# A change to a kernel

A Trainium2 kernel in raw Bass. Each change is traced through the code before it is run; then its result is given, and at the end why.

## The inputs

From the reference program:

~~~python
kernel_name = 'mk_sandwich_d2_jaxref_r8_ec12b3'
~~~

The reference program's inputs, by name, type and shape:

~~~text
L0_attn_x: float32 [4, 512, 256]
L0_attn_rms_w: float32 [256]
L0_attn_wq: float32 [256, 256]
L0_attn_bq: float32 [256]
L0_attn_wk: float32 [256, 256]
L0_attn_bk: float32 [256]
L0_attn_wv: float32 [256, 256]
L0_attn_bv: float32 [256]
L0_attn_wo: float32 [256, 256]
L0_attn_bo: float32 [256]
L0_ffn_Wg: float32 [256, 8]
L0_ffn_w1: float32 [8, 256, 1024]
L0_ffn_w2: float32 [8, 1024, 256]
L1_attn_W_qkv: float32 [768, 256]
L1_attn_W_proj: float32 [256, 256]
L1_ffn_gate_w: float32 [8, 256]
L1_ffn_w_gate: float32 [8, 128, 256]
L1_ffn_w_up: float32 [8, 128, 256]
L1_ffn_w_down: float32 [8, 256, 128]
L1_ffn_sh_gate: float32 [256, 256]
L1_ffn_sh_up: float32 [256, 256]
L1_ffn_sh_down: float32 [256, 256]
L1_ffn_se_gate_w: float32 [1, 256]
~~~

## The kernel

This version passes the check below. Parts that the changes do not touch are left out, as marked.

~~~python
from contextlib import ExitStack
import numpy as np
import concourse.bass as bass
from concourse import mybir
F32 = mybir.dt.float32
BF16 = mybir.dt.bfloat16
F32R = mybir.dt.float32r
I32 = mybir.dt.int32
U32 = mybir.dt.uint32
ALU = mybir.AluOpType
ACT = mybir.ActivationFunctionType
AX_X = mybir.AxisListType.X
P = 128
BATCH, SEQ, D = 4, 512, 256
HEADS, HD = 16, 16
KC = D // P
TPB = SEQ // P
TILES = BATCH * TPB
# ... lines 19 to 23 left out
EPS = 1e-5
# ... lines 25 to 32 left out
HB = E1 + 2
# ... lines 34 to 36 left out
class Joining:
    def __init__(self, nc, ctx, keep, tag, then_stats=True, shift=None):
        self.nc, self.keep, self.then_stats, self.shift = nc, keep, then_stats, shift
        sb = lambda n, shape: ctx.enter_context(nc.sbuf_tensor(f"{tag}_{n}", shape, F32))
        sem = lambda n: ctx.enter_context(nc.semaphore(f"{tag}_{n}"))
# ... lines 42 to 45 left out
        self.gate, self.minus_half = keep["gate"], keep["minus_half"]
# ... lines 47 to 66 left out
    def normalise_tile(self, dve, k, n0, i):
        sub = self.keep["sub"]
# ... lines 69 to 86 left out
    def add(self, dve, k, n0):
        x, sub = self.keep["x"], self.keep["sub"]
# ... lines 89 to 97 left out
    def all_on_vector(self, dve, k, n0):
        for i in range(TPB):
            self.stats_of(self.keep["sub"], n0, i)
        self.sub_variance(dve, k)
        for i in range(TPB):
            self.normalise_tile(dve, k, n0, i)
        self.add(dve, k, n0)
        if self.then_stats:
            for i in range(TPB):
                self.stats_of(self.keep["x"], n0, i)
            self.x_variance(dve, k, n0)
    def sub_root(self, pool, gate, k):
        held(pool, gate, self.var_ready, k * self.VARS + 1)
        self.nc.gpsimd.tensor_tensor(self.inv[:, :], self.var_eps[:, 0, :],
                                     self.minus_half[:, :].to_broadcast([P, TPB]), ALU.pow)\
            .then_inc(self.root_ready, 1)
# ... lines 114 to 189 left out
    last = BATCH - 1
# ... lines 191 to 213 left out
        T, at = start[name]
# ... lines 215 to 218 left out
def attention_phase(nc, keep, w, layer, route, w1=None, w2=None, early=None, stacks=None, wide=None):
# ... lines 220 to 229 left out
    x, sub, mean, rstd, rin = keep["x"], keep["sub"], keep["mean"], keep["rstd"], keep["rin"]
    ident, identb, mask_q, minus_half = keep["ident"], keep["identb"], keep["mask_q"], keep["minus_half"]
# ... lines 232 to 235 left out
    with ExitStack() as ctx:
        def sb(name, shape, dt=F32):
            return ctx.enter_context(nc.sbuf_tensor(f"a{layer}_{name}", shape, dt))
        def psum(name, shape, dt=F32):
            return ctx.enter_context(nc.psum_tensor(f"a{layer}_{name}", shape, dt))
        def sem(name):
            held_sems.append(nc.alloc_semaphore(name=f"a{layer}_{name}"))
            return held_sems[-1]
# ... lines 244 to 246 left out
        identr = sb("identr", [P, P], F32R)
        if rope:
            w_qk, w_v, w_o, w_g, rms_w = early["qk"], early["v"], early["o"], early["g"], early["rms_w"]
            bias, bias_v, bias_o, rot = early["bias"], early["bias_v"], early["bias_o"], (early["rot1"], early["rot2"])
# ... lines 251 to 253 left out
        y_t = sb("y_t", [P, KC, SEQ])
# ... lines 255 to 282 left out
        sub_var, x_var, sub_root, x_root = sem("sub_var"), sem("x_var"), sem("sub_root"), sem("x_root")
# ... lines 284 to 299 left out
            before, ones = sb("before", [P, P], BF16), sb("ones", [P, P], BF16)
# ... lines 301 to 408 left out
        def _(pool):
# ... lines 410 to 438 left out
            def join(b, i):
# ... lines 440 to 512 left out
            for T in range(STEPS + 2):
                b, g = divmod(T, GROUPS)
                for s in range(MAXES):
# ... lines 516 to 553 left out
                    if wide and g == 2 and s in (4, 6) and b < BATCH:
                        n = s // 2 - 2
                        pool.wait_ge(wide_hi, b * len(wide) + n + 1)
                        nc.gpsimd.tensor_tensor(wide_cols(wide[n][2], b), wide_raw[n][:, :, :],
                                                wide_cols(wide[n][1], b).bitcast(F32), ALU.subtract).then_inc(wide_lo, 1)
# ... lines 559 to 569 left out
        def _(act):
            def y_evac(b, c):
                name = ("yt", b, c)
                filled(act, name)
                if rope:
                    nc.scalar.mul(y_t[:, c, :], bank(name)[:, :], rms_w[:, c:c + 1]).then_inc(free(name), 1)
                else:
                    nc.scalar.copy(y_t[:, c, :], bank(name)[:, :]).then_inc(free(name), 1)
            def buffer_free(b, j):
                need(act, pieces_out[j % 2], 32 * (b * PT // 2 + j // 2))
            def upper(b, which):
                act.wait_ge(turned, b * 2 + which + 1)
                buffer_free(b, which)
                nc.scalar.copy(hi[which][:, :], part[which][:, 0, :]).then_inc(hi_done, 1)
            def upper_evac(b, j):
# ... lines 585 to 587 left out
                nc.scalar.copy(hi[at % 2][:, :], bank(name)[:, :]).then_inc(hi_done, 1)
# ... lines 589 to 595 left out
            def less_evac(t, n):
                name = ("nm", t, n)
                filled(act, name)
                nc.scalar.copy(q_less[:, n, :], bank(name)[:, :]).then_inc(free(name), 1)
            def o_evac(b, c):
                name = ("ot", b, c)
                filled(act, name)
                if rope:
                    nc.scalar.activation(o_t[:, c, :], bank(name)[:, :], ACT.Identity,
                                         bias=bias_v[:, c:c + 1]).then_inc(free(name), 1)
                else:
                    nc.scalar.copy(o_t[:, c, :], bank(name)[:, :]).then_inc(free(name), 1)
            def out_evac(b, half):
                name = ("out", b, half)
                filled(act, name)
                n = b * TPB + 2 * half
                nc.scalar.copy(sub[:, n:n + 2, :], bank(name)[:, :].rearrange("p (i d) -> p i d", i=2))\
                    .then_inc(free(name), 1)
            def route_evac(b, c):
# ... lines 615 to 618 left out
                nc.scalar.copy(ry_t[:, c, :], bank(name)[:, :]).then_inc(free(name), 1)
# ... lines 620 to 651 left out
            def clear_stack(i):
                nc.scalar.copy(k_st[i][:, :, :], level(0, k_st[i][:, :, :])).then_inc(cleared_rows, 1)
                nc.scalar.copy(q_st[i][:, :, :], level(0, q_st[i][:, :, :])).then_inc(q_zeroed, 1)
                act.wait_ge(cleared_rows, i + 1)
                for h in range(HPG):
                    base = h % PER_TILE * SLOT
                    rows = k_st[i][base:base + SLOT, h, :]
                    nc.scalar.copy(rows, keep["level"][base:base + SLOT, 1:2].to_broadcast([SLOT, SEQ])).then_inc(ones_in, 1)
            if not rope:
                clear_stack(0)
                nc.scalar.copy(nm[:, :, :, :], level(0, nm[:, :, :, :])).then_inc(v_zeroed, 1)
                for b in range(2):
                    for i in range(TPB):
                        nc.scalar.copy(v[:, b, i, :, HD:VW], level(0, v[:, b, i, :, HD:VW])).then_inc(v_zeroed, 1)
# ... lines 666 to 690 left out
            for T in range(STEPS + 2):
                b, g = divmod(T, GROUPS)
                for s in range(MAXES):
# ... lines 694 to 706 left out
                    if s == 6 and 0 <= T - 2 < STEPS:
# ... lines 708 to 710 left out
                        nc.scalar.copy(pv_sb[:, :], ps_pv[:, :]).then_inc(pv_copied, 1)
# ... lines 712 to 715 left out
                    if rope and (T, s) in ((10, 5), (10, 8), (11, 5), (11, 9)):
# ... lines 717 to 719 left out
                        nc.scalar.copy(w1["hi"][cols], w1["raw"][cols]).then_inc(first_hi, 1)
# ... lines 721 to 725 left out
                    if wide and g == 1 and s in (3, 6) and b < BATCH:
                        n = s // 3 - 1
                        act.wait_ge(wide_in, 32 * (b + 1))
                        nc.scalar.copy(wide_cols(wide[n][1], b), wide_raw[n][:, :, :]).then_inc(wide_hi, 1)
# ... lines 730 to 920 left out
        def _(dve):
            def first_rows():
                for i in range(TPB):
                    nc.vector.tensor_scalar(tile(sub, i), tile(x, i), mean[:, i:i + 1], (rin if rope else rstd)[:, i:i + 1],
                                            ALU.subtract, ALU.mult).then_inc(y_first, 1)
            def small_constants():
                nc.vector.tensor_copy(identr[:, :], ident[:, :]).then_inc(identr_ready, 1)
# ... lines 928 to 930 left out
            def rotate(b, j):
# ... lines 932 to 935 left out
                nc.vector.scalar_tensor_tensor(part[j // 2][:, j % 2, :], bank(name)[:, :], bias[:, j:j + 1],
                                               rot[j % 2][:, :], ALU.add, ALU.mult).then_inc(free(name), 1)
                dve.wait_ge(free(name), FILL[name][1] + 1)
                dve.sem_inc(rotated, 1)
            def turn_first():
                dve.wait_ge(rotated, 4)
                dve.wait_ge(turned, 1)
                nc.vector.tensor_tensor(part[1][:, 0, :], part[1][:, 0, :], part[1][:, 1, :], ALU.add).then_inc(turned, 1)
            def lower_first():
                dve.wait_ge(hi_done, 2)
                dve.wait_ge(pieces, 1)
                nc.vector.tensor_tensor(lo[1][:, :], part[1][:, 0, :], hi[1][:, :].bitcast(F32),
                                        ALU.subtract).then_inc(pieces, 1)
            def lower_evac(b, j):
                name, at = ("pr", b, j), ORDER.index(j)
                dve.wait_ge(hi_done, b * PT + at + 1)
                nc.vector.tensor_tensor(lo[at % 2][:, :], bank(name)[:, :], hi[at % 2][:, :].bitcast(F32),
                                        ALU.subtract).then_inc(free(name), 1)
# ... lines 954 to 960 left out
            def unit_max(t, k):
# ... lines 962 to 964 left out
                if k < 8:
# ... lines 966 to 969 left out
                    nc.vector.tensor_tensor_reduce(masked_s[n % 2][:, 0:wd], ps[:, 0:wd], mask_f[:, SEQ - wd:SEQ], -1.0,
                                                   -NEG, ALU.add, ALU.min, nmax[:, t % 2, i, h:h + 1]).then_inc(a_free, 1)
# ... lines 972 to 995 left out
            def o_norm(t):
# ... lines 997 to 1002 left out
                nc.vector.tensor_tensor(
                    sub[:, b * TPB:(b + 1) * TPB, g * HPG * HD:(g + 1) * HPG * HD].rearrange("p i (h d) -> p i h d", d=HD),
                    ps[:, :, :, 0:HD],
                    rsum[:, :, :].unsqueeze(3).to_broadcast([P, TPB, HPG, HD]), ALU.mult).then_inc(free(name), 1)
            def out_evac(b, half):
                name = ("out", b, half)
                n = b * TPB + 2 * half
                filled(dve, name)
                dve.wait_ge(resid_ready, 2 * b + half + 1)
                nc.vector.tensor_tensor(sub[:, n:n + 2, :], bank(name)[:, :].rearrange("p (i d) -> p i d", i=2),
                                        resid[b % 2][:, 2 * half:2 * half + 2, :], ALU.add).then_inc(free(name), 1)
# ... lines 1014 to 1018 left out
            def variance(which, b):
# ... lines 1020 to 1026 left out
                nc.vector.tensor_scalar(var_eps[:, which, :], moments[:, which, :, 1], EPS, None,
                                        ALU.add).then_inc((sub_var, x_var)[which], 1)
            def ln_join(b, i):
                n = b * TPB + i
                if i == 0:
                    dve.wait_ge(sub_root, b + 1)
                nc.vector.scalar_tensor_tensor(tile(x, n), tile(sub, n), inv[:, i:i + 1], tile(x, n), ALU.mult,
                                               ALU.add).then_inc(joined, 1)
# ... lines 1035 to 1039 left out
            def route_rows(b, i):
# ... lines 1041 to 1043 left out
                nc.vector.tensor_scalar(tile(sub, n), tile(x, n), mean[:, n:n + 1], rstd[:, n:n + 1], ALU.subtract,
                                        ALU.mult).then_inc(ry_ready, 1)
# ... lines 1046 to 1060 left out
            def choose_at(b):
                at = slice(b * TPB, (b + 1) * TPB)
                peak = top[:, at, 0:1]
                nc.vector.tensor_tensor(ex_in[:, at, 0:E0], logits[:, at, :], peak.to_broadcast([P, TPB, E0]),
                                        ALU.subtract).then_inc(to_exp, 1)
                nc.vector.tensor_tensor(ex_in[:, at, E0:E0 + 2], top[:, at, 0:2], peak.to_broadcast([P, TPB, 2]),
                                        ALU.subtract).then_inc(to_exp, 1)
# ... lines 1068 to 1083 left out
            def place(b):
# ... lines 1085 to 1097 left out
                nc.vector.tensor_tensor(put_at[:, :, at], far[:, :, at], slot[:, :, at], ALU.add).then_inc(slots_ready, 1)
# ... lines 1099 to 1109 left out
            def first_variance():
# ... lines 1111 to 1121 left out
                nc.vector.tensor_scalar(n_var[:, at], n_moments[:, at, 1], EPS, None, ALU.add).then_inc(n_var_ready, 1)
                nc.vector.tensor_copy(mean[:, at], n_moments[:, at, 0])
            def first_square():
                at = slice(TPB, TILES)
                dve.wait_ge(n_root, 1)
                nc.vector.tensor_tensor(n_sq[:, at], n_moments[:, at, 1], rstd[:, at], ALU.mult).then_inc(n_chain, 1)
                dve.wait_ge(n_chain, 3)
                nc.vector.tensor_tensor(n_sq[:, at], n_sq[:, at], rstd[:, at], ALU.mult).then_inc(n_chain, 1)
                dve.wait_ge(n_chain, 4)
                nc.vector.tensor_scalar(n_var[:, at], n_sq[:, at], EPS, None, ALU.add).then_inc(n_var_ready, 1)
            def first_scale():
                at = slice(TPB, TILES)
                dve.wait_ge(n_root, 2)
                nc.vector.tensor_tensor(rin[:, at], rin[:, at], rstd[:, at], ALU.mult).then_inc(n_chain, 1)
            def combine_sum(b, i):
                n = b * TPB + i
                dve.wait_ge(gathered[n % DEEP], 32 * (n // DEEP + 1))
                nc.vector.tensor_scalar(rows2[n % DEEP][:, 0, :], rows2[n % DEEP][:, 0, :], gates[:, 0, n:n + 1], None,
                                        ALU.mult).then_inc(scaled_done, 1)
                dve.wait_ge(scaled_done, n + 1)
                nc.vector.scalar_tensor_tensor(tile(sub, n), rows2[n % DEEP][:, 1, :], gates[:, 1, n:n + 1],
                                               rows2[n % DEEP][:, 0, :], ALU.mult, ALU.add).then_inc(summed, 1)
                dve.wait_ge(summed, n + 1)
                nc.vector.bn_stats(c_stats[:, i, :], tile(sub, n)).then_inc(c_stats_done[0], 1)
            def combine_variance(which, b):
# ... lines 1147 to 1153 left out
                nc.vector.tensor_scalar(c_var[:, which, :], c_moments[:, which, :, 1], EPS, None,
                                        ALU.add).then_inc(c_var_ready[which], 1)
            def combine_join(b, i):
# ... lines 1157 to 1159 left out
                nc.vector.scalar_tensor_tensor(tile(x, n), tile(sub, n), c_inv[:, i:i + 1], tile(x, n), ALU.mult,
                                               ALU.add).then_inc(c_joined, 1)
                if i == TPB - 1:
                    nc.vector.tensor_tensor(shift[:, b * TPB:(b + 1) * TPB], c_moments[:, 0, :, 0], c_inv[:, :], ALU.mult)
            def combine_stats(b, i):
                dve.wait_ge(c_joined, b * TPB + i + 1)
                nc.vector.bn_stats(c_stats[:, i, :], tile(x, b * TPB + i)).then_inc(c_stats_done[1], 1)
# ... lines 1167 to 1302 left out
            else:
                dve.wait_ge(x_root, 1)
                for i in range(TPB):
                    nc.vector.tensor_scalar(tile(sub, i), tile(x, i), mean[:, i:i + 1], rstd[:, i:i + 1], ALU.subtract,
                                            ALU.mult).then_inc(y_first, 1)
# ... lines 1308 to 1310 left out
def setup_phase(nc, keep, x_in, early, stacks, w):
    x, ident, identb = keep["x"], keep["ident"], keep["identb"]
    with ExitStack() as ctx:
# ... lines 1314 to 1331 left out
        def _(act):
            act.wait_ge(built, 3)
            nc.scalar.activation(keep["first"][:, :], keep["minus_half"][:, :], ACT.Exp).then_inc(keep["table_in"], 1)
            act.wait_ge(keep["table_in"], 1)
            for i in (0, 2):
                act.wait_ge(rows_zeroed[i], 1)
                for h in range(HPG):
                    rows = slice(h * 32, h * 32 + 32)
                    nc.scalar.copy(k_st[i][rows, h, :], keep["level"][rows, 1:2].to_broadcast([32, SEQ])).then_inc(ones_put, 1)
# ... lines 1341 to 1353 left out
        def _(pool):
            nc.gpsimd.memset(keep["minus_half"][:, :], -0.5).then_inc(built, 1)
# ... lines 1356 to 1359 left out
            nc.gpsimd.memset(keep["sub"][:, TILES - CLEAR:TILES, :], 0.0).then_inc(built, 1)
# ... lines 1361 to 1368 left out
def norm_phase(nc, keep):
    x, mean, rstd, rin = keep["x"], keep["mean"], keep["rstd"], keep["rin"]
    lo, hi = 0, TPB
    with ExitStack() as ctx:
        def sb(n, shape, dt=F32):
            return ctx.enter_context(nc.sbuf_tensor(f"norm_{n}", shape, dt))
        def sem(n):
            return ctx.enter_context(nc.semaphore(f"norm_{n}"))
# ... lines 1377 to 1379 left out
        minus_half = keep["minus_half"]
# ... lines 1381 to 1383 left out
        def _(pool):
            for r, out in enumerate((rstd, rin)):
                pool.wait_ge(var_ready, r + 1)
                nc.gpsimd.tensor_tensor(out[:, lo:hi], var_eps[:, :], minus_half[:, :].to_broadcast([P, TPB]),
                                        ALU.pow).then_inc(root_ready, 1)
        @block.vector
        def _(dve):
# ... lines 1391 to 1403 left out
            nc.vector.tensor_scalar(var_eps[:, :], moments[:, :, 1], EPS, None, ALU.add).then_inc(var_ready, 1)
# ... lines 1405 to 1408 left out
            nc.vector.tensor_scalar(var_eps[:, :], mean_sq[:, :], EPS, None, ALU.add).then_inc(var_ready, 1)
            dve.wait_ge(root_ready, 2)
            after(nc.vector.tensor_tensor(rin[:, lo:hi], rin[:, lo:hi], rstd[:, lo:hi], ALU.mult))
def keep_all(nc, ctx):
    def sb(name, shape, dt=F32):
        return ctx.enter_context(nc.sbuf_tensor(f"kept_{name}", shape, dt))
    return {"x": sb("x", [P, XT, D]), "sub": sb("sub", [P, XT, D]), "mean": sb("mean", [P, XT]),
# ... lines 1416 to 1418 left out
            "gate": ctx.enter_context(nc.semaphore("gate"))}
# ... lines 1420 to 1430 left out
def expert_phase(nc, keep, w, w1, w2):
    ident = keep["ident"]
    PAIR = 2
    HALF = CAP // 2
    U_FILLS, T_FILLS, O_FILLS = 2 * FC, -(-KC * CT // 4), -(-CT // 2)
    U_BANKS, T_BANKS, O_BANKS = 4, 2, 2
    W2_AT = 5
    with ExitStack() as ctx:
        def sb(n, shape, dt=F32):
            return ctx.enter_context(nc.sbuf_tensor(f"exp_{n}", shape, dt))
        def sem(n):
            return ctx.enter_context(nc.semaphore(f"exp_{n}"))
        def banks(n, count):
            return [ctx.enter_context(nc.psum_tensor(f"exp_ps_{n}{i}", [P, SEQ], F32)) for i in range(count)]
# ... lines 1445 to 1448 left out
        ps_u, ps_t, ps_o = banks("u", U_BANKS), banks("t", T_BANKS), banks("o", O_BANKS)
        rows_in, stored = [[sem(f"{n}{i}") for i in range(PAIR)] for n in ("rows_in", "stored")]
        w1_in, w2_in = sem("w1_in"), sem("w2_in")
        u_full, u_hi, u_free = sem("u_full"), sem("u_hi"), sem("u_free")
        t_full, t_hi, t_free = sem("t_full"), sem("t_hi"), sem("t_free")
# ... lines 1454 to 1456 left out
        gate = keep["gate"]
# ... lines 1458 to 1469 left out
        def store(sp, it, p):
            held(sp, gate, o_free, fills(it, p, O_FILLS, O_FILLS + O_BANKS))
            sp.dma_start(results[bass.ds((it * PAIR + p) * CAP, CAP), :].rearrange(
                "(p t) d -> p (t d)", t=CT), out[p][:, :]).then_inc(stored[p], 16)
        block = ctx.enter_context(nc.Block())
        @block.sync
        def _(sp):
            for p in range(PAIR):
                sp.sem_inc(stored[p], 16)
# ... lines 1479 to 1500 left out
            for n in range(O_FILLS):
                cols = slice(n * SEQ, min((n + 1) * SEQ, CT * D))
                sp.wait_ge(o_free, E0 * O_FILLS - O_FILLS + n + 1 + O_BANKS)
                sp.dma_start(results[(E0 - 1) * CAP:E0 * CAP, :].rearrange("(p t) d -> p (t d)", t=CT)[:, cols],
                             out[PAIR - 1][:, cols]).then_inc(stored[PAIR - 1], 16)
            sp.wait_ge(stored[0], 16 * (E0 // PAIR + 1))
            sp.wait_ge(stored[PAIR - 1], 16 * (E0 // PAIR + O_FILLS))
        @block.gpsimd
        def _(pool):
            pool.sem_inc(w1_ready, 1)
            def lower(of, hi_ready, count, ready):
                held(pool, gate, hi_ready, count)
                nc.gpsimd.tensor_tensor(of["lo"][:, :, :], of["raw"][:, :, :], of["hi"][:, :, :].bitcast(F32),
                                        ALU.subtract).then_inc(ready, 1)
# ... lines 1515 to 1519 left out
        def _(act):
            def t_upper(it, p, n):
                src, dst = t_block(n)
                act.wait_ge(t_full, fills(it, p, T_FILLS, n + 1))
                nc.scalar.copy(x_t[0][:, dst], ps_t[(p * T_FILLS + n) % T_BANKS][:, src]).then_inc(t_hi, 1)
            def upper(of, loaded, count, ready):
                act.wait_ge(loaded, count)
                nc.scalar.copy(of["hi"][:, :, :], of["raw"][:, :, :]).then_inc(ready, 1)
# ... lines 1528 to 1543 left out
        def _(dve):
            dve.sem_inc(u_free, U_BANKS)
            dve.sem_inc(t_free, T_BANKS)
            dve.sem_inc(o_free, O_BANKS)
            def t_lower(it, p, n):
                src, dst = t_block(n)
                dve.wait_ge(t_hi, fills(it, p, T_FILLS, n + 1))
                nc.vector.tensor_tensor(x_t[1][:, dst], ps_t[(p * T_FILLS + n) % T_BANKS][:, src],
                                        x_t[0][:, dst].bitcast(F32), ALU.subtract).then_inc(t_free, 1)
            def out_copy(it, p, n):
                width = min(SEQ, CT * D - n * SEQ)
                dve.wait_ge(o_full, fills(it, p, O_FILLS, n + 1))
                if n == 0:
                    dve.wait_ge(stored[p], it * 16 + 16)
# ... lines 1558 to 1561 left out
            with dve.Fori(0, E0 // PAIR) as it:
                for p in range(PAIR):
                    for n in range(U_FILLS):
                        f, half = divmod(n, 2)
                        cols = slice(half * HALF, (half + 1) * HALF)
                        dve.wait_ge(u_hi, fills(it, p, U_FILLS, n + 1))
                        nc.vector.scalar_tensor_tensor(h[1][:, f, cols], ps_u[n % U_BANKS][:, 0:HALF], 0.0,
                                                       h[0][:, f, cols].bitcast(F32), ALU.max,
                                                       ALU.subtract).then_inc(u_free, 1)
# ... lines 1571 to 1577 left out
        def _(pe):
            def transposes(it, p, fill):
                pe.wait_ge(t_free, fills(it, p, T_FILLS, fill + 1))
                bank = ps_t[(p * T_FILLS + fill) % T_BANKS]
                for n in range(4 * fill, min(4 * fill + 4, KC * CT)):
                    c, t = divmod(n, CT)
                    last = nc.tensor.transpose(bank[:, n % 4 * P:(n % 4 + 1) * P],
                                               rows[p % PAIR][:, t, c * P:(c + 1) * P], ident[:, :])
# ... lines 1586 to 1598 left out
            def outputs(it, p, t):
# ... lines 1600 to 1604 left out
                for f in range(FC):
                    if t == 0:
                        pe.wait_ge(u_free, fills(it, p, U_FILLS, U_BANKS + 2 * f + 1))
                    for n, (i, j) in enumerate(PASSES):
                        last = nc.tensor.matmul(bank[:, t % 2 * D:(t % 2 + 1) * D], h[i][:, f, t * P:(t + 1) * P],
# ... lines 1610 to 1616 left out
            with pe.Fori(0, E0 // PAIR) as it:
                for p in range(PAIR):
                    pe.wait_ge(t_free, fills(it, p, T_FILLS, T_FILLS + T_BANKS))
# ... lines 1620 to 1628 left out
def dense_phase(nc, keep, w, wide, out):
    x, sub, mean, rstd, ident = keep["x"], keep["sub"], keep["mean"], keep["rstd"], keep["ident"]
    NE = E1 + 1
    NR = NE + NE % 2
    LO_AT = 16
    BLOCKS = BATCH * HB
    H_BUFS = 4
    DOWN_LAG = 3
    with ExitStack() as ctx:
        def sb(n, shape, dt=F32):
            return ctx.enter_context(nc.sbuf_tensor(f"dense_{n}", shape, dt))
        def psum(n, shape, dt=F32):
            return ctx.enter_context(nc.psum_tensor(f"dense_{n}", shape, dt))
        def sem(n):
            return ctx.enter_context(nc.semaphore(f"dense_{n}"))
# ... lines 1644 to 1646 left out
        w_r, w_r_raw = pair("w_r", [P, KC, NR]), sb("w_r_raw", [P, KC, NR])
        w_down, w_down_raw = pair("w_down", [P, HB, D]), sb("w_down_raw", [P, HB, D])
        y_t = pair("y_t", [P, 2, KC, SEQ])
# ... lines 1650 to 1656 left out
        select, identr = sb("select", [P, NE, P], F32R), sb("identr", [P, P], F32R)
        gated, product, mixed = [[sb(f"{n}{i}", [P, SEQ]) for i in range(2)] for n in ("gated", "product", "mixed")]
        h = pair("h", [P, H_BUFS, SEQ])
        ps_g, ps_u, ps_x, ps_t = [psum(f"ps_{n}", [P, SEQ]) for n in "guxt"]
        ps_d = [[psum(f"ps_d{i}{j}", [P, SEQ]) for j in range(2)] for i in range(2)]
        w_in, down_in, consts, r_ready = sem("w_in"), sem("down_in"), sem("consts"), sem("r_ready")
        parts_clear, selects = sem("parts_clear"), sem("selects")
        down_hi, down_lo = sem("down_hi"), sem("down_lo")
        y_ready, y_hi, t_full, t_free = sem("y_ready"), sem("y_hi"), sem("t_full"), sem("t_free")
        chain, diff_ready, two_ready, mix_ready = sem("chain"), sem("diff_ready"), sem("two_ready"), sem("mix_ready")
        g_full, silu_done, u_full, product_done = sem("g_full"), sem("silu_done"), sem("u_full"), sem("product_done")
        x_full, mixed_done, h_hi, h_lo = sem("x_full"), sem("mixed_done"), sem("h_hi"), sem("h_lo")
        down_done, out_done, stored, gate = sem("down_done"), sem("out_done"), sem("stored"), keep["gate"]
        shift_sum, shift_ready = sb("shift_sum", [P, TILES]), sem("shift_ready")
# ... lines 1671 to 1686 stand in the diff
                           allow_small_or_imprecise_dtypes=True).then_inc(consts, 1)
            nc.gpsimd.memset(mix_parts[:, :, :].bitcast(F32), 0.0).then_inc(parts_clear, 1)
            nc.gpsimd.tensor_tensor(select[:, :, :], ident[:, 0:NE].unsqueeze(2).to_broadcast([P, NE, P]),
                                    ident[:, LO_AT:LO_AT + NE].unsqueeze(2).to_broadcast([P, NE, P]),
                                    ALU.add).then_inc(selects, 1)
            for m in range(BLOCKS + 1):
                b, n = divmod(m, HB)
                if m < HB:
                    pool.wait_ge(down_hi, n + 1)
                    nc.gpsimd.tensor_tensor(w_down[1][:, n, :], w_down_raw[:, n, :], w_down[0][:, n, :].bitcast(F32),
                                            ALU.subtract).then_inc(down_lo, 1)
                if m > 0:
                    pool.wait_ge(h_hi, m)
                    nc.gpsimd.tensor_tensor(h[1][:, (m - 1) % H_BUFS, :], mixed[(m - 1) % 2][:, :],
                                            h[0][:, (m - 1) % H_BUFS, :].bitcast(F32), ALU.subtract).then_inc(h_lo, 1)
                if n in (0, 1) and b + 1 < BATCH:
                    for i in range(2 * n, 2 * n + 2):
                        at = (b + 1) * TPB + i
                        nc.gpsimd.tensor_scalar(sub[:, at, :], x[:, at, :], mean[:, at:at + 1], rstd[:, at:at + 1],
                                                ALU.subtract, ALU.mult).then_inc(y_ready, 1)
                if m == 4:
                    late.sub_root(pool, gate, 0)
                if m == 9:
# ... lines 1710 to 1723 stand in the diff
                nc.scalar.activation(mix[:, :, E1], scores[:, :, E1], ACT.Sigmoid).then_inc(two_ready, 1)
            def mix_evac(b):
                act.wait_ge(t_full, b * 4 + 4)
                nc.scalar.copy(mix_t[:, b % 2, :], ps_t[:, :]).then_inc(t_free, 1)
            def out_evac(b, j):
                act.wait_ge(down_done, (b + 1) * HB)
                nc.scalar.copy(sub[:, b * TPB + 2 * j:b * TPB + 2 * j + 2, :],
                               ps_d[b % 2][j][:, :].rearrange("p (i d) -> p i d", i=2)).then_inc(out_done, 1)
            for c in range(KC):
                y_upper(0, c)
            for m in range(BLOCKS + 1):
                b, n = divmod(m, HB)
                if m < BLOCKS:
# ... lines 1737 to 1740 left out
                if m < HB:
                    act.wait_ge(down_in, 16)
                    nc.scalar.copy(w_down[0][:, n, :], w_down_raw[:, n, :]).then_inc(down_hi, 1)
# ... lines 1744 to 1747 left out
                if m > 0:
                    act.wait_ge(mixed_done, m)
                    if m > H_BUFS:
                        act.wait_ge(down_done, m - H_BUFS)
                    nc.scalar.copy(h[0][:, (m - 1) % H_BUFS, :], mixed[(m - 1) % 2][:, :]).then_inc(h_hi, 1)
                if n in (2, 3) and b + 1 < BATCH:
                    y_upper(b + 1, n - 2)
                if n in (3, 4) and 0 < b < BATCH:
                    out_evac(b - 1, n - 3)
                if n == 6 and b + 1 < BATCH:
# ... lines 1758 to 1765 stand in the diff
                for n, (i, j) in enumerate(PASSES):
                    last = nc.tensor.matmul(out, lhs(i), rhs(j), start=(first and n == 0),
                                            stop=(final and n == len(PASSES) - 1), skip_group_check=True)
                return last
# ... lines 1770 to 1779 stand in the diff
                pe.wait_ge(t_free, b * 4 + 2)
                if b == 0:
                    pe.wait_ge(r_ready, 2)
                for i in range(TPB):
                    for c in range(KC):
                        last = exact(ps_t[:, i * NR:(i + 1) * NR], lambda m: y_t[m][:, b % 2, c, i * P:(i + 1) * P],
                                     lambda m: w_r[m][:, c, :], c == 0, c == KC - 1)
                last.then_inc(t_full, 1)
            def mix_transposes(b):
                pe.wait_ge(t_free, b * 4 + 3)
                pe.wait_ge(mix_ready, b + 1)
                for i in range(TPB):
                    last = nc.tensor.matmul(ps_t[:, i * P:(i + 1) * P], mix_parts[:, i, :], identr[:, :], start=True,
                                            stop=True, skip_group_check=True)
# ... lines 1794 to 1804 stand in the diff
                if m > 0:
                    pe.wait_ge(product_done, m)
                for c in range(KC):
                    last = exact(ps_u[:, :], lambda k: w_up[k][:, c, n * H1:(n + 1) * H1],
                                 lambda k: y_t[k][:, b % 2, c, :], c == 0, c == KC - 1)
                last.then_inc(u_full, 1)
            def spread(m):
                b, n = divmod(m, HB)
                if n == 0:
                    pe.wait_ge(t_free, b * 4 + 4)
                if m == 0:
                    pe.wait_ge(selects, 1)
                else:
                    pe.wait_ge(mixed_done, m)
                nc.tensor.matmul(ps_x[:, :], select[:, min(n, E1), :], mix_t[:, b % 2, :], start=True,
                                 stop=True).then_inc(x_full, 1)
            def down(m):
                b, n = divmod(m, HB)
                if b == 0:
                    pe.wait_ge(down_lo, n + 1)
                if n == 0 and b > 1:
                    pe.wait_ge(out_done, (b - 1) * 2)
                pe.wait_ge(h_lo, m + 1)
                for i in range(TPB):
# ... lines 1829 to 1845 stand in the diff
                if b + 1 < BATCH:
                    if n in (2, 3):
                        transposes(b + 1, n - 2)
                    if n == 5:
                        score(b + 1)
                    if n == 8:
                        mix_transposes(b + 1)
        @block.vector
        def _(dve):
# ... lines 1855 to 1868 stand in the diff
                dve.wait_ge(chain, b * CHAIN_N + c)
            def choose(b):
                dve.wait_ge(t_full, b * 4 + 3)
                nc.vector.tensor_copy(scores[:, :, :], ps_t[:, 0:TPB * NR].rearrange("p (i e) -> p i e", e=NR)[:, :, 0:NE])\
                    .then_inc(t_free, 1)
                dve.wait_ge(t_free, b * 4 + 3)
                for i in range(TPB):
                    last = nc.vector.max(top[:, i, :], scores[:, i, 0:E1])
                after(last, b, 1)
                for i in range(TPB):
                    last = nc.vector.max_index(top_at[:, i, :], top[:, i, :], scores[:, i, 0:E1])
                nc.vector.tensor_tensor(diff[:, 0, :], top[:, :, 0], top[:, :, 1], ALU.subtract)
                after(nc.vector.tensor_tensor(diff[:, 1, :], top[:, :, 1], top[:, :, 0], ALU.subtract), b, 2)
                dve.sem_inc(diff_ready, 1)
                after(nc.vector.tensor_copy(top_atf[:, :, :], top_at[:, :, 0:2]), b, 3)
                if b == 0:
                    dve.wait_ge(consts, 1)
                for k in range(2):
                    last = nc.vector.tensor_tensor(hot[:, k, :, :], numbers[:, :].unsqueeze(1).to_broadcast([P, TPB, E1]),
                                                   top_atf[:, :, k:k + 1].to_broadcast([P, TPB, E1]), ALU.is_equal)
                after(last, b, 4)
            def weigh(b):
                dve.wait_ge(two_ready, b * 2 + 2)
                for k in range(2):
                    last = nc.vector.tensor_tensor(hot[:, k, :, :], hot[:, k, :, :],
                                                   two[:, k, :].unsqueeze(2).to_broadcast([P, TPB, E1]), ALU.mult)
                after(last, b, 5)
                after(nc.vector.tensor_tensor(mix[:, :, 0:E1], hot[:, 0, :, :], hot[:, 1, :, :], ALU.add), b, 6)
                if b == 0:
                    dve.wait_ge(parts_clear, 1)
                else:
                    dve.wait_ge(t_full, (b - 1) * 4 + 4)
                after(nc.vector.tensor_copy(mix_parts[:, :, 0:NE], mix[:, :, :]), b, 7)
# ... lines 1902 to 1912 stand in the diff
                    dve.wait_ge(silu_done, m + 1)
                    dve.wait_ge(u_full, m + 1)
                    if m > 1:
                        dve.wait_ge(mixed_done, m - 1)
# ... lines 1917 to 1923 stand in the diff
                    if m > 2:
                        dve.wait_ge(h_lo, m - 2)
                    nc.vector.tensor_tensor(mixed[(m - 1) % 2][:, :], product[(m - 1) % 2][:, :], ps_x[:, :],
                                            ALU.mult).then_inc(mixed_done, 1)
                if b + 1 < BATCH:
                    if n in (2, 3):
                        y_lower(b + 1, n - 2)
                    if n == 5:
                        choose(b + 1)
                    if n == 7:
                        weigh(b + 1)
                if m == 2:
                    for i in range(TPB):
                        late.stats_of(sub, late_row, i)
                if m == 3:
                    late.sub_variance(dve, 0)
                if m == 6:
                    for i in range(TPB):
                        late.normalise_tile(dve, 0, late_row, i)
                if m == 7:
                    late.add(dve, 0, late_row)
                if m == 8:
                    for i in range(TPB):
                        late.stats_of(x, late_row, i)
                    late.x_variance(dve, 0, late_row)
                if 0 < b < BATCH:
                    if n == 4:
                        dve.wait_ge(out_done, b * 2)
                        for i in range(TPB):
                            join.stats_of(sub, (b - 1) * TPB, i)
                        join.sub_variance(dve, b - 1)
                    if n == 6:
# ... lines 1956 to 1963 stand in the diff
        scratch = [nc.dram_tensor(f"scratch{i}", (2, n, 3, P, SEQ), F32, kind="Internal").ap() for i, n in enumerate((2, 4))]
        dispatched = nc.dram_tensor("dispatched", ((E0 + 1) * CAP, D), F32, kind="Internal").ap()
        results = nc.dram_tensor("results", (SLOTS, D), F32, kind="Internal").ap()
        keep["cleared"] = ctx.enter_context(nc.semaphore("cleared"))
        keep["x_loaded"] = [ctx.enter_context(nc.semaphore(f"x_loaded{b}")) for b in range(BATCH)]
        keep["early_in"] = {n: ctx.enter_context(nc.semaphore(f"early_{n}")) for n in EARLY | SECOND}
        keep["first_rows"] = ctx.enter_context(nc.semaphore("first_rows"))
        keep["table_in"] = ctx.enter_context(nc.semaphore("table_in"))
        route = {"gates": ctx.enter_context(nc.sbuf_tensor("gates", [P, 2, TILES], F32)),
                 "get_at": ctx.enter_context(nc.sbuf_tensor("get_at", [P, 2, TILES], U32))}
        with ExitStack() as moe:
            w1 = {part: moe.enter_context(nc.sbuf_tensor(f"w1_{part}", [P, KC, FF], F32 if part == "raw" else F32R))
                  for part in ("raw", "hi", "lo")}
            w1["rows"] = moe.enter_context(nc.sbuf_tensor("exp_rows0", [P, CT, D], F32))
            w2 = {"raw": moe.enter_context(nc.sbuf_tensor("w2_raw", [P, FC, D], F32))}
# ... lines 1979 to 1981 left out
            with ExitStack() as soon:
                early = {n: soon.enter_context(nc.sbuf_tensor(f"early_{n}", shape, F32))
# ... lines 1984 to 1988 left out
            w2 |= {part: moe.enter_context(nc.sbuf_tensor(f"w2_{part}", [P, FC, D], F32R)) for part in ("hi", "lo")}
            expert_phase(nc, keep, experts, w1, w2)
        wide = [(io[f"m1_{n}"], *(ctx.enter_context(nc.sbuf_tensor(f"w_{n}_{part}", [P, KC, HB * H1], F32R))
                                  for part in ("hi", "lo"))) for n in ("gate", "up")]
# ... lines 1993 to 1995 left out
def laid_out(inputs):
# ... lines 1997 to 2009 left out
    r["a1_qk"] = chunked(np.stack([head_columns(qkv[:, n * D:(n + 1) * D], list(range(HD)), half)
                                   for n in range(2) for half in (every[:HEADS // 2], every[HEADS // 2:])], axis=1))
    r["a1_v"], r["a1_o"] = chunked(qkv[:, 2 * D:3 * D]), chunked(a["L1_attn_W_proj"].T)
    f = {n[len("L1_ffn_"):]: v for n, v in a.items() if n.startswith("L1_ffn_")}
    r["m1_r"] = chunked(np.concatenate([f["gate_w"], f["se_gate_w"], np.zeros_like(f["se_gate_w"])]).T)
    for n in ("gate", "up"):
        r[f"m1_{n}"] = chunked(np.concatenate([f[f"w_{n}"].reshape(E1 * H1, D), f[f"sh_{n}"]]).T)
    down = np.concatenate([f["w_down"].transpose(0, 2, 1).reshape(E1 * H1, D), f["sh_down"].T])
    r["m1_down"] = chunked(down)
    return {n: np.ascontiguousarray(v) for n, v in r.items()}
def kernel(**inputs):
# ... lines 2021 to 2026 left out
    out = nc.dram_tensor("out", (BATCH, SEQ, D), F32, kind="ExternalOutput").ap()
    program(nc, io, out)
    return run_bass_kernel_spmd(nc, [arrays], core_ids=[0]).results[0]["out"]
~~~

## The check

Each version is built for the chip and then run in the instruction-level simulator with its race detector on. The run must end, and the outputs must be finite and agree with the reference within bounds. A version can fail by a data race, a semaphore race, a deadlock, NaN or inf, wrong values, a read of memory that it has not written, or a refusal by the build. The simulator fills memory that was never written with NaN and refuses most reads of bytes that still belong to an earlier tile.

## Change 1, to the kernel above

~~~diff
--- before.py
+++ after.py
@@ -1671,16 +1671,29 @@
         join = Joining(nc, ctx, keep, "dense_join", then_stats=False, shift=shift_sum)
         late, late_row = Joining(nc, ctx, keep, "late"), (BATCH - 1) * TPB
         CHAIN_N = 8
+        last_down, last_stats, last_moments = sem("last_down"), sem("last_stats"), sem("last_moments")
+        last_var, last_root, last_offset = sem("last_var"), sem("last_root"), sem("last_offset")
+        last_sums, last_rows, x_shifted = sem("last_sums"), sem("last_rows"), sem("x_shifted")
+        l_stats, l_moments = sb("l_stats", [P, TPB, 6]), sb("l_moments", [P, TPB, 2])
+        l_var, l_inv, l_offset = sb("l_var", [P, TPB]), sb("l_inv", [P, TPB]), sb("l_offset", [P, TPB])
+        def rows_bank(b, c):
+            return ps_x if (b, c) == (0, 1) else ps_t
+        def last_tile(i):
+            return ps_d[(BATCH - 1) % 2][i // 2][:, i % 2 * D:(i % 2 + 1) * D]
         block = ctx.enter_context(nc.Block())
         @block.sync
         def _(sp):
             sp.dma_start(w_r_raw[:, :, :], w["r"]).then_inc(w_in, 16)
             sp.dma_start(w_down_raw[:, :, :], w["down"]).then_inc(down_in, 16)
-            for b in range(BATCH):
+            for b in range(BATCH - 1):
                 sp.wait_ge(join.joined, b + 1)
                 sp.dma_start(out[b].rearrange("(n p) d -> p n d", p=P),
                              x[:, b * TPB:(b + 1) * TPB, :]).then_inc(stored, 16)
-            sp.wait_ge(stored, 16 * BATCH)
+            for j in range(2):
+                sp.wait_ge(last_rows, 2 * j + 2)
+                sp.dma_start(out[BATCH - 1].rearrange("(n p) d -> p n d", p=P)[:, 2 * j:2 * j + 2, :],
+                             x[:, late_row + 2 * j:late_row + 2 * j + 2, :]).then_inc(stored, 16)
+            sp.wait_ge(stored, 16 * (BATCH + 1))
         @block.gpsimd
         def _(pool):
             nc.gpsimd.iota(numbers[:, :], [[1, E1]], base=0, channel_multiplier=0,
@@ -1710,14 +1723,17 @@
                     late.x_root(pool, gate, 0, late_row)
                 if n == 5 and 0 < b < BATCH:
                     join.sub_root(pool, gate, b - 1)
-            join.sub_root(pool, gate, BATCH - 1)
+            for j in range(2):
+                pool.wait_ge(last_var, j + 1)
+                nc.gpsimd.tensor_tensor(l_inv[:, 2 * j:2 * j + 2], l_var[:, 2 * j:2 * j + 2],
+                                        keep["minus_half"][:, :].to_broadcast([P, 2]), ALU.pow).then_inc(last_root, 1)
         @block.scalar
         def _(act):
             def y_upper(b, c):
                 act.wait_ge(t_full, b * 4 + c + 1)
                 if b > 1:
                     act.wait_ge(u_full, (b - 1) * HB)
-                nc.scalar.copy(y_t[0][:, b % 2, c, :], ps_t[:, :]).then_inc(y_hi, 1)
+                nc.scalar.copy(y_t[0][:, b % 2, c, :], rows_bank(b, c)[:, :]).then_inc(y_hi, 1)
             def sigmoids(b):
                 act.wait_ge(diff_ready, b + 1)
                 nc.scalar.activation(two[:, :, :], diff[:, :, :], ACT.Sigmoid).then_inc(two_ready, 1)
@@ -1758,8 +1774,11 @@
                     sigmoids(b + 1)
                 if n == 8 and b + 1 < BATCH:
                     mix_evac(b + 1)
-            for j in range(2):
-                out_evac(BATCH - 1, j)
+            for i in range(TPB):
+                act.wait_ge(last_offset, i // 2 + 1)
+                act.wait_ge(last_sums, i + 1)
+                nc.scalar.activation(x[:, late_row + i, :], x[:, late_row + i, :], ACT.Identity,
+                                     bias=l_offset[:, i:i + 1]).then_inc(last_rows, 1)
         @block.tensor
         def _(pe):
             def exact(out, lhs, rhs, first, final):
@@ -1770,10 +1789,9 @@
             def transposes(b, c):
                 if b > 0:
                     pe.wait_ge(y_ready, b * TPB)
-                if b * 4 + c > 0:
                     pe.wait_ge(t_free, b * 4 + c)
                 for i in range(TPB):
-                    last = nc.tensor.transpose(ps_t[:, i * P:(i + 1) * P], sub[:, b * TPB + i, c * P:(c + 1) * P],
+                    last = nc.tensor.transpose(rows_bank(b, c)[:, i * P:(i + 1) * P], sub[:, b * TPB + i, c * P:(c + 1) * P],
                                                ident[:, :])
                 last.then_inc(t_full, 1)
             def score(b):
@@ -1794,11 +1812,13 @@
                 last.then_inc(t_full, 1)
             def hidden(m):
                 b, n = divmod(m, HB)
-                if n == 0:
+                if n == 0 and b > 0:
                     pe.wait_ge(t_free, b * 4 + 2)
                 if m > 0:
                     pe.wait_ge(silu_done, m)
                 for c in range(KC):
+                    if m == 0:
+                        pe.wait_ge(t_free, c + 1)
                     last = exact(ps_g[:, :], lambda k: w_gate[k][:, c, n * H1:(n + 1) * H1],
                                  lambda k: y_t[k][:, b % 2, c, :], c == 0, c == KC - 1)
                 last.then_inc(g_full, 1)
@@ -1829,17 +1849,22 @@
                     last = exact(ps_d[b % 2][i // 2][:, i % 2 * D:(i % 2 + 1) * D],
                                  lambda k: h[k][:, m % H_BUFS, i * P:(i + 1) * P], lambda k: w_down[k][:, n, :],
                                  n == 0 and i % 2 == 0, n == HB - 1)
-                last.then_inc(down_done, 1)
+                    if m == BLOCKS - 1 and i % 2 == 1:
+                        last.then_inc(last_down, 1)
+                if m < BLOCKS - 1:
+                    last.then_inc(down_done, 1)
             for c in range(KC):
                 transposes(0, c)
-            score(0)
             for m in range(BLOCKS + DOWN_LAG):
                 b, n = divmod(m, HB)
                 if m < BLOCKS:
                     hidden(m)
-                if m == 1:
+                if m == 0:
+                    score(0)
+                if m == 2:
                     mix_transposes(0)
-                if 0 < m <= BLOCKS:
+                    spread(0)
+                if 1 < m <= BLOCKS:
                     spread(m - 1)
                 if m >= DOWN_LAG:
                     down(m - DOWN_LAG)
@@ -1855,14 +1880,9 @@
             nc.vector.tensor_tensor(shift_sum[:, :], keep["shift"][:, 0, :], keep["shift"][:, 1, :],
                                     ALU.add).then_inc(shift_ready, 1)
             dve.wait_ge(shift_ready, 1)
-            dve.wait_ge(w_in, 16)
-            nc.vector.tensor_copy(w_r[0][:, :, :], w_r_raw[:, :, :]).then_inc(r_ready, 1)
-            dve.wait_ge(r_ready, 1)
-            nc.vector.tensor_tensor(w_r[1][:, :, :], w_r_raw[:, :, :], w_r[0][:, :, :].bitcast(F32),
-                                    ALU.subtract).then_inc(r_ready, 1)
             def y_lower(b, c):
                 dve.wait_ge(y_hi, b * 2 + c + 1)
-                nc.vector.tensor_tensor(y_t[1][:, b % 2, c, :], ps_t[:, :], y_t[0][:, b % 2, c, :].bitcast(F32),
+                nc.vector.tensor_tensor(y_t[1][:, b % 2, c, :], rows_bank(b, c)[:, :], y_t[0][:, b % 2, c, :].bitcast(F32),
                                         ALU.subtract).then_inc(t_free, 1)
             def after(ins, b, c):
                 ins.then_inc(chain, 1)
@@ -1902,11 +1922,37 @@
                 after(nc.vector.tensor_tensor(mix_parts[:, :, LO_AT:LO_AT + NE], mix[:, :, :],
                                               mix_parts[:, :, 0:NE].bitcast(F32), ALU.subtract), b, 8)
                 dve.sem_inc(mix_ready, 1)
+            def gate_parts():
+                dve.wait_ge(w_in, 16)
+                nc.vector.tensor_copy(w_r[0][:, :, :], w_r_raw[:, :, :]).then_inc(r_ready, 1)
+                dve.wait_ge(r_ready, 1)
+                nc.vector.tensor_tensor(w_r[1][:, :, :], w_r_raw[:, :, :], w_r[0][:, :, :].bitcast(F32),
+                                        ALU.subtract).then_inc(r_ready, 1)
+                nc.vector.tensor_copy(identr[:, :], ident[:, :]).then_inc(r_ready, 1)
+                dve.wait_ge(r_ready, 3)
+            def last_half(j):
+                for i in (2 * j, 2 * j + 1):
+                    if i % 2 == 0:
+                        dve.wait_ge(last_down, j + 1)
+                    nc.vector.bn_stats(l_stats[:, i, :], last_tile(i)).then_inc(last_stats, 1)
+                dve.wait_ge(last_stats, 2 * j + 2)
+                for i in (2 * j, 2 * j + 1):
+                    nc.vector.bn_aggr(l_moments[:, i, :], l_stats[:, i, :]).then_inc(last_moments, 1)
+                dve.wait_ge(last_moments, 2 * j + 2)
+                nc.vector.tensor_scalar(l_var[:, 2 * j:2 * j + 2], l_moments[:, 2 * j:2 * j + 2, 1], EPS, None,
+                                        ALU.add).then_inc(last_var, 1)
+            def last_join(j):
+                dve.wait_ge(last_root, j + 1)
+                at = slice(2 * j, 2 * j + 2)
+                nc.vector.scalar_tensor_tensor(l_offset[:, at], l_moments[:, at, 0], -1.0, l_inv[:, at], ALU.mult,
+                                               ALU.mult).then_inc(last_offset, 1)
+                for i in (2 * j, 2 * j + 1):
+                    n = late_row + i
+                    nc.vector.scalar_tensor_tensor(x[:, n, :], last_tile(i), l_inv[:, i:i + 1], x[:, n, :], ALU.mult,
+                                                   ALU.add).then_inc(last_sums, 1)
             for c in range(KC):
                 y_lower(0, c)
-            nc.vector.tensor_copy(identr[:, :], ident[:, :]).then_inc(r_ready, 1)
-            dve.wait_ge(r_ready, 3)
-            choose(0)
+            gate_parts()
             for m in range(BLOCKS + 1):
                 b, n = divmod(m, HB)
                 if m < BLOCKS:
@@ -1917,7 +1963,12 @@
                     nc.vector.tensor_tensor(product[m % 2][:, :], gated[m % 2][:, :], ps_u[:, :],
                                             ALU.mult).then_inc(product_done, 1)
                 if m == 0:
+                    choose(0)
                     weigh(0)
+                if BLOCKS - TPB <= m < BLOCKS:
+                    n = m - BLOCKS + TPB + late_row
+                    nc.vector.tensor_scalar(x[:, n, :], x[:, n, :], shift_sum[:, n:n + 1], None,
+                                            ALU.subtract).then_inc(x_shifted, 1)
                 if m > 0:
                     dve.wait_ge(x_full, m)
                     dve.wait_ge(product_done, m)
@@ -1956,8 +2007,11 @@
                         for i in range(TPB):
                             join.normalise_tile(dve, b - 1, (b - 1) * TPB, i)
                         join.add(dve, b - 1, (b - 1) * TPB)
-            dve.wait_ge(out_done, BATCH * 2)
-            join.all_on_vector(dve, BATCH - 1, (BATCH - 1) * TPB)
+            dve.wait_ge(x_shifted, TPB)
+            for j in range(2):
+                last_half(j)
+            for j in range(2):
+                last_join(j)
 def program(nc, io, out):
     with ExitStack() as ctx:
         keep = keep_all(nc, ctx)
~~~

### Trace

1. The hunks in order.
- Sync and setup: new semaphores `last_*` and `x_shifted`, small `l_*` tiles, `rows_bank`, `last_tile`; batch 3 is stored in two halves gated by `last_rows`; the final `stored` count is 16*5.
- Pool tail: `l_inv` from `l_var` replaces `join.sub_root(3)`.
- ACT: `y_upper` reads `rows_bank`; the tail adds `l_offset` to `x` and increments `last_rows`.
- PE: transposes of (0,1) go to `ps_x`; `hidden(0)` waits per c; `score(0)` moves after `hidden(0)`; `mix_transposes(0)` and `spread(0)` move to m=2; the last `down` increments `last_down` twice.
- DVE: `gate_parts` comes after `y_lower`; `choose(0)` moves into m=0; an `x` shift is placed in the last four blocks, assigning `n`; the tail is `last_half` and `last_join`.

2. First transposes. `transposes(0,0)` fills `ps_t` (`t_full` 1) and `transposes(0,1)` fills `ps_x` (2). Does `spread(0)` overwrite `ps_x` too early? It waits `t_free >= 4`, reached only after `y_lower(0,0)`, `y_lower(0,1)`, `choose(0)` and `mix_evac(0)`. `y_lower(0,1)` itself waits `y_hi` 2, so both readers are finished. `score(0)` writes `ps_t` after `t_free >= 2`, and both readers of the first fill precede that count. Closed for both banks.

3. `hidden(0)`: c=0 waits `t_free` 1, c=1 waits 2. Each is incremented by the `y_lower` that wrote `y_t[1]` for that c, after the `y_hi` count for `y_t[0]`. Both halves of each operand are complete before the read. For b=1, `transposes(1,c)` keeps `pe.wait_ge(t_free, b * 4 + c)` under `if b > 0`, giving 4 and 5.

4. Gate weights. `score(0)` waits `r_ready` 2: first `w_r[0]`, then `w_r[1]`, with the `identr` copy third. DVE is a strict FIFO by the Trainium skill's TensorE page, and all three increments come from it. `identr` is first read by `mix_transposes(0)`, behind `mix_ready` 1. That follows `dve.wait_ge(r_ready, 3)` in `gate_parts`. Closed.

5. Start-up cycle question. DVE at m=0 issues product 0 (needs `silu_done` 1 and `u_full` 1), then `choose(0)` (needs `t_full` 3 from `score(0)`, issued after `hidden(0)`), then `weigh(0)`, which needs the sigmoids. PE `hidden(1)` needs `silu_done` 1 and `product_done` 1, both available. `hidden(2)` needs `silu_done` 2 and `product_done` 2. DVE m=1 issues product 1 before `dve.wait_ge(x_full, m)`, so PE reaches `mix_transposes(0)`. The place of ACT's `sigmoids(0)` and `mix_evac(0)` is in omitted lines. With the first after silu 0 and the second after silu 1, nothing cycles; this stays unproved.

6. PE at m=2: `spread(0)` gives `x_full` 1, DVE m=1 gives `mixed_done` 1, and `spread(1)` waits exactly that. `transposes(1,0)` then needs `y_ready` 4. Pool issues two tiles at m=0 and two at m=1 after `h_hi` 1, which ACT gives after `mixed_done` 1. No loop there.

7. DVE middle and last blocks. The loop begins with `b, n = divmod(m, HB)`. The new block runs for `BLOCKS - TPB <= m < BLOCKS`, the last four m, and executes `n = m - BLOCKS + TPB + late_row`. `late_row` is 12, so the loop's own `n` becomes 12, 13, 14, 15. Is `n` read again in the same trip? Yes: further down stand `if 0 < b < BATCH:`, `if n == 4:` and `if n == 6:`. The last holds `join.normalise_tile(dve, b - 1, ...)` and `join.add(dve, b - 1, ...)`. Under b=3 these finish batch 2.

8. Does position 6 fall inside the last four? That needs HB from 7 to 10. `HB = E1 + 2`, and E1's definition is left out, so the printed code must bound it. `mix_transposes(b + 1)` is issued only at `n == 8`, and the next batch needs it, so HB is at least 9. Upper side: `LO_AT = 16` separates `mix_parts[:, :, 0:NE]` from `mix_parts[:, :, LO_AT:LO_AT + NE]` with `NE = E1 + 1`, so E1 is at most 15. The schedule packs its per-batch work into n from 0 to 8. `top` is filled by `max`, with two entries used as the expert choice. Eight experts, HB 10 and BLOCKS 40, is the natural count within 7 to 15, though E1's definition is not printed.

9. With HB=10: at m=34, b=3 and n=4, before the new block applies, so `join.stats_of` and `join.sub_variance(dve, 2)` run. Pool at m=35, n=5, runs `join.sub_root(pool, gate, 2)` on its own `n`. At DVE m=36 the pair is b=3, n=6; the new block sets n to 12; `n == 6` is false. m=37 to 39 carry 13 to 15, and m=40 has b=4. So `join.add(dve, 2, 8)` is never issued. For earlier batches, m=16 and m=26 lie outside the range and their joins are issued.

10. Who waits for that join? Sync: `for b in range(BATCH - 1): sp.wait_ge(join.joined, b + 1)`, so b=2 waits for 3. `join.add` ran for batches 0 and 1 only, and the old tail call `join.all_on_vector(dve, BATCH - 1, ...)` was removed. By the wait's own counting `joined` stops at 2. The sync queue stays there, and the stores of batches 2 and 3 never start.

11. The tail. `last_down` reaches 1 after i=1 and 2 after i=3, and tiles 0,1 and 2,3 lie in the separate tensors `ps_d[1][0]` and `ps_d[1][1]`, so DVE reads the first while PE writes the second. ACT's largest `down_done` wait, at m=40, is 36, below the 39 still given. `x` of batch 3 is shifted at m=36 to 39, after the Pool reads that made `y_ready` 16, which DVE has observed through `y_hi`. `last_join` follows `dve.wait_ge(x_shifted, TPB)`. `bn_stats` and `scalar_tensor_tensor` each take one PSUM tensor, within the PSUM page's limit for VectorE.

12. Tail counts: `last_var` 1 and 2, `last_root` 1 and 2, `last_offset` 1 and 2, `last_sums` 1 to 4, `last_rows` 1 to 4, against sync waits 2 and 4. These are consistent. Pool reads `l_var` after `last_var`; ACT reads `l_offset` after `last_offset`. No race appears.

13. Weighing. The start-up reorder and tail close on the printed lines, apart from ACT's unseen placement. The overwritten `n` in the DVE loop drops batch 2's join on every schedule when HB is 9 or 10. The forecast is a hang: sync waits for `join.joined` 3 without end. What remains uncertain is E1; with 9 or more experts the shadowed name would do no harm.

Verdict before the run: it deadlocks (chance of passing: 9 in 100).

### Result

The version deadlocked.

~~~text
DeadlockException: Deadlock detected!
simulate(): machine quiescent with 5 timeline(s) still parked — deadlock:
  The program has branches, so an instruction said to be still to come may never run.
  Core 0: SP is stuck at I-9976 (DMACopy, kernel.py:1690): dense_join_joined (Sem177) is 2 and must be >= 3. Everything found on this core that adds to it has run; DVE I-12228 (EventSemaphore, just before kernel.py:1963) is the last in program order.
  Core 0: ACT is stuck at I-12397 (EventSemaphore, just after kernel.py:1780): barrier_Pool_Activation_PE_DVE_SP_release (Sem97) is 0 and must be >= 1. PL I-12406 (EventSemaphore) would add 4, but comes 1 instruction after I-12405, where PL is stuck.
  Core 0: PL is stuck at I-12405 (EventSemaphore, just after kernel.py:1728): barrier_Pool_Activation_PE_DVE_SP_gather (Sem96) is 3 and must be >= 4. SP I-12402 (Drain, just after kernel.py:1694) would add 1, but comes 4 instructions after I-9976, where SP is stuck.
  Core 0: PE is stuck at I-12399 (EventSemaphore, just after kernel.py:1786): barrier_Pool_Activation_PE_DVE_SP_release (Sem97) is 0 and must be >= 1. PL I-12406 (EventSemaphore) would add 4, but comes 1 instruction after I-12405, where PL is stuck.
  Core 0: DVE is stuck at I-12401 (EventSemaphore, just after kernel.py:1951): barrier_Pool_Activation_PE_DVE_SP_release (Sem97) is 0 and must be >= 1. PL I-12406 (EventSemaphore) would add 4, but comes 1 instruction after I-12405, where PL is stuck.
~~~

## Trying a fix

Steps 7, 9 and 10 found it: SP holds at `dense_join_joined` 2 against 3 because the `x` shift assigns `n = m - BLOCKS + TPB + late_row` over the loop's own `n`. The shift needs a name of its own, so that the later tests on `n` see the block number again.

~~~diff
--- before.py
+++ after.py
@@ -1967,6 +1967,6 @@
                     weigh(0)
                 if BLOCKS - TPB <= m < BLOCKS:
-                    n = m - BLOCKS + TPB + late_row
-                    nc.vector.tensor_scalar(x[:, n, :], x[:, n, :], shift_sum[:, n:n + 1], None,
+                    row = m - BLOCKS + TPB + late_row
+                    nc.vector.tensor_scalar(x[:, row, :], x[:, row, :], shift_sum[:, row:row + 1], None,
                                             ALU.subtract).then_inc(x_shifted, 1)
                 if m > 0:
~~~

With `row` in the shift, `n == 6` holds at b=3 and batch 2's join is issued, so `joined` reaches 3 and SP goes on to the last stores. No count or tile changes. The remaining risk is a fault the hang hid: the join's own handling of `shift_sum` in left-out lines, or wrong values in the last batch. The tail counts in steps 11 and 12 agree on the printed lines, so a pass is likely. Chance of passing: 88 in 100.

The patched version passed the check.

The run confirms that renaming the shift's index to `row` lets SP get past its wait and that the values hold; the patched version was not run on a chip. The patch cures the fault, adds no wait and gives up nothing of the change. The forecast's worry about how the join handles `shift_sum` was a guess at left-out lines, and the pass shows no fault there.

## Why change 1 failed

The deciding rule is Python's: a name reassigned in a loop body keeps the new value for every later read in that trip, until it is assigned again. It comes from the code. Before the change, no printed line of that DVE loop assigned `n` after `divmod`, so `if n == 6:` read the block's position in every trip. A chip would hang too, by the code: no instruction in the program supplies the third increment (not run).

The trace in hindsight. The forecast was right. Steps 7, 9 and 10 decided it.

Step 11 is false in "the Pool reads that made `y_ready` 16": the printed Pool loop adds four for each of batches 1 to 3, so 12, and `transposes(3, c)` waits for 12. The ordering it argued still holds. Step 7 is loose in "the last four m": DVE's loop is `range(BLOCKS + 1)`, so these are the four trips before the final one, as step 9's m=36 to 39 and m=40 show.

Step 8 leaned on a guess that E1 is 8, its definition being left out. The result settles that position 6 of the last batch lies in the four trips that reassign `n`, hence HB 9 or 10 given the printed `n == 8`. Step 5 left ACT's placement open. The failing run shows ACT, PE, Pool and DVE all at the final barrier, so the start-up order does not cycle. The trace named no second fault, and the patched version passed with the rename alone.

To carry over. When a block is inserted in the middle of a Python loop body, check every name it assigns against later reads of that name in the same trip. Where such a read decides whether an increment is issued, count the increments against the waits on other queues, above all when a tail call that also incremented is removed.
